# Rework of the Wo/FFN half of a raw-Bass transformer layer: FFN activations kept in float32r, weight residual splits moved to GpSimd, wider pipelining of the first layernorm, and new bank use in the down projection

A Trainium2 kernel in raw Bass, reviewed for correctness before it was run.

## The reference

~~~python
import numpy as np
import jax
import jax.numpy as jnp
def _softmax(x, axis=-1):
    return jax.nn.softmax(x, axis=axis)
def _gelu(x):
    return jax.nn.gelu(x, approximate=True)
def _silu(x):
    return jax.nn.silu(x)
def _sigmoid(x):
    return jax.nn.sigmoid(x)
def _layernorm(x, axis=-1, eps=1e-05):
    m = jnp.mean(x, axis=axis, keepdims=True)
    v = jnp.var(x, axis=axis, keepdims=True)
    return (x - m) / jnp.sqrt(v + eps)
def _scatter_add(tgt, idx, src, axis=0):
    return tgt.at[idx].add(src)
def _segment_sum(src, seg, n):
    return jax.ops.segment_sum(src, seg, n)
kernel_name = 'mk_seq_postln_d1_jaxref_r8_59decb'
def setup_inputs(seed: int=0):
    np.random.seed(seed)
    _w = jnp.asarray
    def _L0_attn_setup():
        import jax, jax.numpy as jnp
        import numpy as np
        B, T, D = (2, 256, 512)
        H, KVH = (32, 8)
        HD = D // H
        key = jax.random.key(seed)
        ks = jax.random.split(key, 5)
        s = 0.02
        return {'x': jax.random.normal(ks[0], (B, T, D), dtype=jnp.float32), 'Wq': jax.random.normal(ks[1], (D, D), dtype=jnp.float32) * s, 'bq': jnp.zeros((D,), dtype=jnp.float32), 'Wk': jax.random.normal(ks[2], (D, KVH * HD), dtype=jnp.float32) * s, 'bk': jnp.zeros((KVH * HD,), dtype=jnp.float32), 'Wv': jax.random.normal(ks[3], (D, KVH * HD), dtype=jnp.float32) * s, 'bv': jnp.zeros((KVH * HD,), dtype=jnp.float32), 'Wo': jax.random.normal(ks[4], (D, D), dtype=jnp.float32) * s, 'bo': jnp.zeros((D,), dtype=jnp.float32)}
    _L0_attn_in = _L0_attn_setup()
    def _L0_ffn_setup():
        import jax, jax.numpy as jnp
        import numpy as np
        HIDDEN = 512
        INTER = 1376
        def _ternary_quantize(w):
            scale = jnp.mean(jnp.abs(w))
            return jnp.clip(jnp.round(w / scale), -1.0, 1.0) * scale
        key = jax.random.key(seed)
        kx, kg, ku, kd = jax.random.split(key, 4)
        x = jax.random.normal(kx, (2, 256, HIDDEN), dtype=jnp.float32)
        w_gate = _ternary_quantize(jax.random.normal(kg, (INTER, HIDDEN), dtype=jnp.float32) * 0.02)
        w_up = _ternary_quantize(jax.random.normal(ku, (INTER, HIDDEN), dtype=jnp.float32) * 0.02)
        w_down = _ternary_quantize(jax.random.normal(kd, (HIDDEN, INTER), dtype=jnp.float32) * 0.02)
        return {'x': x, 'w_gate': w_gate, 'w_up': w_up, 'w_down': w_down}
    _L0_ffn_in = _L0_ffn_setup()
    _d = {'L0_attn_x': _L0_attn_in['x'], 'L0_attn_Wq': _L0_attn_in['Wq'], 'L0_attn_bq': _L0_attn_in['bq'], 'L0_attn_Wk': _L0_attn_in['Wk'], 'L0_attn_bk': _L0_attn_in['bk'], 'L0_attn_Wv': _L0_attn_in['Wv'], 'L0_attn_bv': _L0_attn_in['bv'], 'L0_attn_Wo': _L0_attn_in['Wo'], 'L0_attn_bo': _L0_attn_in['bo'], 'L0_ffn_w_gate': _L0_ffn_in['w_gate'], 'L0_ffn_w_up': _L0_ffn_in['w_up'], 'L0_ffn_w_down': _L0_ffn_in['w_down']}
    _x0 = _d['L0_attn_x']
    _d['L0_attn_x'] = jax.random.normal(jax.random.fold_in(jax.random.key(seed), 1), (4, 256, 512), dtype=_x0.dtype)
    del _x0
    return _d
def reference(L0_attn_x, L0_attn_Wq, L0_attn_bq, L0_attn_Wk, L0_attn_bk, L0_attn_Wv, L0_attn_bv, L0_attn_Wo, L0_attn_bo, L0_ffn_w_gate, L0_ffn_w_up, L0_ffn_w_down):
    def _L0_attn_ref(x, Wq, bq, Wk, bk, Wv, bv, Wo, bo):
        import jax, jax.numpy as jnp
        import numpy as np
        B, T, D = (2, 256, 512)
        H, KVH = (32, 8)
        HD = D // H
        b, t, d = x.shape
        h, kvh = (H, KVH)
        hd = d // h
        q = (x @ Wq + bq).reshape(b, t, h, hd).transpose(0, 2, 1, 3)
        k = (x @ Wk + bk).reshape(b, t, kvh, hd).transpose(0, 2, 1, 3)
        v = (x @ Wv + bv).reshape(b, t, kvh, hd).transpose(0, 2, 1, 3)
        rep = h // kvh
        k = jnp.repeat(k, rep, axis=1)
        v = jnp.repeat(v, rep, axis=1)
        scale = 1.0 / np.sqrt(hd).astype(np.float32)
        scores = jnp.einsum('bhqd,bhkd->bhqk', q, k) * scale
        mask = jnp.triu(jnp.full((t, t), -jnp.inf, dtype=scores.dtype), k=1)
        scores = scores + mask
        attn = jax.nn.softmax(scores, axis=-1)
        out = jnp.einsum('bhqk,bhkd->bhqd', attn, v)
        out = out.transpose(0, 2, 1, 3).reshape(b, t, d)
        out = out @ Wo + bo
        return out
    def _L0_ffn_ref(x, w_gate, w_up, w_down):
        import jax, jax.numpy as jnp
        import numpy as np
        HIDDEN = 512
        INTER = 1376
        def _ternary_quantize(w):
            scale = jnp.mean(jnp.abs(w))
            return jnp.clip(jnp.round(w / scale), -1.0, 1.0) * scale
        xf = x.astype(jnp.float32) / 128.0
        gate = jnp.einsum('bsh,ih->bsi', xf, w_gate)
        up = jnp.einsum('bsh,ih->bsi', xf, w_up)
        inter = jax.nn.silu(gate) * up
        inter_q = jnp.trunc(jnp.clip(inter * 128.0, -128.0, 127.0)).astype(jnp.int8)
        down = jnp.einsum('bsi,hi->bsh', inter_q.astype(jnp.float32), w_down)
        out = jnp.trunc(jnp.clip(down * 128.0, -128.0, 127.0)).astype(jnp.int8)
        return out
    x = L0_attn_x
    x = _layernorm(x + _L0_attn_ref(x, L0_attn_Wq, L0_attn_bq, L0_attn_Wk, L0_attn_bk, L0_attn_Wv, L0_attn_bv, L0_attn_Wo, L0_attn_bo), axis=-1)
    x = _layernorm(x + _L0_ffn_ref(x, L0_ffn_w_gate, L0_ffn_w_up, L0_ffn_w_down), axis=-1)
    return x
_drawn_inputs = setup_inputs
def setup_inputs(seed=0):
    import zlib
    import numpy as np
    out = dict(_drawn_inputs(seed))
    spreads = {'L0_attn_bq': (0.0, 0.8),
     'L0_attn_bk': (0.0, 0.8),
     'L0_attn_bv': (0.0, 0.1),
     'L0_attn_bo': (0.0, 0.1)}
    factors = {'L0_attn_Wq': 8.0, 'L0_attn_Wk': 8.0}
    for name, (base, spread) in spreads.items():
        noise = np.random.default_rng([zlib.crc32(name.encode()), seed]).standard_normal(out[name].shape)
        drawn = base * np.exp(spread * noise) if base else spread * noise
        out[name] = jnp.asarray(drawn.astype(out[name].dtype))
    for name, factor in factors.items():
        out[name] = (out[name] * factor).astype(out[name].dtype)
    return out
~~~

## The kernel before

This version passed the check below.

Parts that the change does not touch are left out, as marked.

~~~python
from contextlib import ExitStack
import concourse.bass as bass
from concourse import mybir
ALU = mybir.AluOpType
ACT = mybir.ActivationFunctionType
AX = mybir.AxisListType
F32 = mybir.dt.float32
F32R = mybir.dt.float32r
BF16 = mybir.dt.bfloat16
I16 = mybir.dt.int16
I32 = mybir.dt.int32
P = 128
BANK = 512
LN_EPS = 1e-5
MASKED = -1e30
ROUND_TO_INT = 1.5 * 2.0 ** 23
TRUNC_OFFSET = 0.5 - 2.0 ** -13
ABS_12_BITS = 0x7FFFF000
def layer(nc, xT, x_tok, w_qkv, b_qkv, w_o, b_o, w_gate_up, w_down, out):
    D, N = xT.shape
    T = 256
    HD = 16
    H = D // HD
    KV = (w_qkv.shape[1] - D) // 2 // HD
    REP = H // KV
    NB = N // T
    TT = N // P
    C = D // P
    I_TILES = w_down.shape[0]
    HALF = N // 2
    TTH = TT // 2
    STEPS = NB * KV
    SH = STEPS // 2
    UNIT = 4
    UH = UNIT * REP
    KVD = KV * HD
    QKV = D + 2 * KVD
    W4 = 4 * HD
    EXTRA = 3 * HD
    LAG2, LAGV, LAGT = 6, 7, 8
    SCALE = float(HD) ** -0.5
    assert REP == 4 and C == 4 and T == 2 * P and QKV == 768
    ctx = ExitStack()
    with ctx:
        def keep(name, shape, dt):
            return ctx.enter_context(nc.sbuf_tensor(name, shape, dt))
        def sem(name):
            return ctx.enter_context(nc.semaphore(name))
        bank = [ctx.enter_context(nc.psum_tensor(f"bank{i}", [P, BANK], F32)) for i in range(8)]
# ... lines 50 to 59 left out
        def in_turn(stack):
            return lambda name, shape, dt: stack.enter_context(nc.sbuf_tensor(name, shape, dt))
        with ExitStack() as first:
            sb = in_turn(first)
            o_tok = sb("o_tok", [P, TT, D], F32)
            with ExitStack() as attention:
# ... lines 66 to 74 left out
                QT = sb("QT", [P, H // 2, HALF], F32R)
# ... lines 76 to 90 left out
        with ExitStack() as ffn:
# ... lines 92 to 94 left out
            x1 = sb("x1", [P, TT, D], F32)
            gu_raw = sb("gate_up_raw", [P, 2, 2, C, P], F32)
            wd_raw = sb("w_down_raw", [P, 2, D], F32)
            guh = sb("gate_up_hi", [P, 2, 2, C, P], F32R)
            gul = sb("gate_up_lo", [P, 2, 2, C, P], F32R)
            oh = sb("oT_hi", [P, 2, C, P], F32R)
            ol = sb("oT_lo", [P, 2, C, P], F32R)
            y = sb("y", [P, 2, D], F32)
            x1h = sb("x1T_hi", [P, C, N], F32R)
            x1l = sb("x1T_lo", [P, C, N], F32R)
            inter_q = sb("inter_q", [P, I_TILES, N], BF16)
            inter_r = sb("inter_r", [P, 2, I_TILES, P], F32R)
            silu_g = sb("silu_g", [P, 2, BANK], F32)
            val = sb("val", [P, 2, BANK], F32)
            mag = sb("mag", [P, 2, BANK], F32)
            floor_mag = sb("floor_mag", [P, 2, BANK], I16)
            sign = sb("sign", [P, 2, BANK], BF16)
            q_int = sb("q_int", [P, 2, BANK], BF16)
        w_in = [sem(f"w_in{c}") for c in range(C)]
        x_in = [sem(f"x_in{c}") for c in range(C)]
        x2_in, bias_in, max_in, wo_in, x1_in = sem("x2_in"), sem("bias_in"), sem("max_in"), sem("wo_in"), sem("x1_in")
        raw_in = [sem("raw_in0"), sem("raw_in1")]
        stored = [sem("stored0"), sem("stored1")]
# ... lines 118 to 125 left out
        max_t, max_hi, max_lo = sem("max_t"), sem("max_hi"), sem("max_lo")
        st_done, exp_done, pv_done = sem("st_done"), sem("exp_done"), sem("pv_done")
        o_out, o_t, sum_inv, o_norm = sem("o_out"), sem("o_t"), sem("sum_inv"), sem("o_norm")
        wo_hi, wo_lo, x_bo = sem("wo_hi_s"), sem("wo_lo_s"), sem("x_bo")
        ot_done, ot_hi, ot_lo, wo_done = sem("ot_done"), sem("ot_hi"), sem("ot_lo"), sem("wo_done")
        y_done, var_done, std_done, x1_done = sem("y_done"), sem("var_done"), sem("std_done"), sem("x1_done")
        x1_t, x1_hi, x1_lo = sem("x1_t"), sem("x1_hi"), sem("x1_lo")
        gu_hi, gu_lo, wd_hi, wd_lo = sem("gu_hi"), sem("gu_lo"), sem("wd_hi"), sem("wd_lo")
        gate_done, up_done, silu_done, val_done = sem("gate_done"), sem("up_done"), sem("silu_done"), sem("val_done")
        sign_done, inter_done, inter_cast = sem("sign_done"), sem("inter_done"), sem("inter_cast")
        down_done, dval_done, dsign_done = sem("down_done"), sem("dval_done"), sem("dsign_done")
        var2_done, std2_done, out_done = sem("var2_done"), sem("std2_done"), sem("out_done")
        dve_step = sem("dve_step")
        STEPS_ALL = STEPS
        TR = H // 2 // 4 + KV // 4
        def at(s):
            return s // KV, s % KV, s // KV % (NB // 2)
        PAIRED = (I_TILES - 1) // 2
        def out_of_bank(copy, n, j, tok, done):
            src = bank[4 + n % 4][:, :].rearrange("p (k q) -> p k q", k=4)
            if j < H // 8:
                copy(QT[:, 4 * j:4 * j + 4, tok], src).then_inc(done, 1)
            else:
                g = 4 * (j - H // 8)
                copy(KTe[0:W4, g:g + 4, tok], src[0:W4])
                copy(KTo[W4:P, g:g + 4, tok], src[W4:P]).then_inc(done, 1)
        block = ctx.enter_context(nc.Block())
        @block.sync
        def _(sp):
# ... lines 155 to 172 left out
            for u in range(SH // UNIT):
                maxima(u)
            sp.wait_ge(stack_t, TR * TT)
            sp.dma_start(wo_raw[:, :, :], w_o.rearrange("(c p) n -> p c n", p=P)).then_inc(wo_in, 16)
            sp.dma_start(x1[:, :, :], x_tok.rearrange("(t p) d -> p t d", p=P)).then_inc(x1_in, 16)
            def weights(t, slot):
                sp.dma_start(gu_raw[:, slot], w_gate_up[t]).then_inc(raw_in[slot], 16)
                sp.dma_start(wd_raw[:, slot], w_down[t]).then_inc(raw_in[slot], 16)
            weights(0, 0)
            weights(1, 1)
# ... lines 183 to 189 left out
            for split in (gu_hi, gu_lo, wd_hi, wd_lo):
                sp.wait_ge(split, I_TILES - 2)
            weights(I_TILES - 1, 0)
            for tt in range(TT):
                sp.wait_ge(out_done, tt + 1)
                sp.dma_start(out[tt * P:(tt + 1) * P, :], y[:, tt % 2, :]).then_inc(stored[tt % 2], 16)
            for k in range(2):
                sp.wait_ge(stored[k], 16 * TT // 2)
        @block.gpsimd
        def _(pool):
            nc.gpsimd.memset(identity[:, :], 0.0).then_inc(zeroed, 1)
            nc.gpsimd.memset(identity_bf[:, :], 0.0).then_inc(zeroed, 1)
            nc.gpsimd.memset(later_keys[:, :, :], 0.0).then_inc(zeroed, 1)
            nc.gpsimd.memset(early_queries[:, :, :], 0.0).then_inc(zeroed, 1)
            pool.wait_ge(zeroed, 4)
            for m in (identity, identity_bf):
                nc.gpsimd.affine_select(out=m[:, :], in_=m[:, :], compare_op=ALU.not_equal, fill=1.0, base=0,
                                        pattern=[[-1, P]], channel_multiplier=1).then_inc(consts, 1)
            for m, sign_of_key in ((later_keys, -1), (early_queries, 1)):
                nc.gpsimd.affine_select(out=m[:, :, :], in_=m[:, :, :], compare_op=ALU.is_ge, fill=MASKED, base=0,
                                        pattern=[[0, REP], [sign_of_key, P]],
                                        channel_multiplier=-sign_of_key).then_inc(consts, 1)
            nc.gpsimd.memset(q_stack[:, :, :, EXTRA:W4], 0.0).then_inc(consts, 1)
            for j in range(2):
                nc.gpsimd.memset(k_stack[:, :, :, W4 * j + EXTRA:W4 * j + EXTRA + 2], 1.0).then_inc(consts, 1)
                nc.gpsimd.memset(k_stack[:, :, :, W4 * j + EXTRA + 2:W4 * (j + 1)], 0.0).then_inc(consts, 1)
            nc.gpsimd.memset(eps_col[:, :], LN_EPS).then_inc(consts, 1)
            pool.wait_ge(consts, 10)
            nc.gpsimd.memset(KTe[W4:P, :, :].bitcast(F32), 0.0).then_inc(consts, 1)
            pool.wait_ge(consts, 11)
            nc.gpsimd.memset(KTo[0:W4, :, :].bitcast(F32), 0.0).then_inc(consts, 1)
            pool.wait_ge(consts, 12)
            nc.gpsimd.memset(v_ones[:, :, :, HD:2 * HD], 1.0).then_inc(consts, 1)
            def stack_q_lo(tt):
                par = tt % 2
                pool.wait_ge(q_hi, tt + 1)
                q = qkv_rows[:, par, 0:D].rearrange("p (h d) -> p h d", d=HD)
                nc.gpsimd.tensor_tensor(q_stack[:, par, :, 2 * HD:EXTRA].bitcast(F32R), q,
                                        q_stack[:, par, :, 0:HD], ALU.subtract).then_inc(q_lo, 1)
            for half in range(2):
                for tt in range(TTH * half, TTH * (half + 1)):
                    stack_q_lo(tt)
            pool.wait_ge(x1_in, 16)
            pool.wait_ge(bias_in, 32)
            for tt in range(TT):
                nc.gpsimd.tensor_tensor(x1[:, tt, :], x1[:, tt, :], bo_rows[:, :], ALU.add).then_inc(x_bo, 1)
        @block.tensor
        def _(pe):
            def mm(out, lhsT, rhs, start, stop, shared=False):
                return nc.tensor.matmul(out, lhsT, rhs, start=start, stop=stop, skip_group_check=shared)
            def qkv(tt):
                tok = slice(tt % TTH * P, tt % TTH * P + P)
                for part, (cols, b, done, free) in enumerate((
                        (slice(0, D), bank[tt % 2], q_done, q_biased),
                        (slice(D, QKV), bank[2 + tt % 2], kv_done, kv_biased))):
                    if tt >= 2:
                        pe.wait_ge(free, tt - 1)
                    for c in range(C):
                        if part == 0:
# ... lines 249 to 251 left out
                            if tt % TTH == 0:
                                pe.wait_ge(x_hi, C * (tt // TTH) + c + 1)
                                pe.wait_ge(x_lo, C * (tt // TTH) + c + 1)
                        o = b[:, 0:cols.stop - cols.start]
                        mm(o, xh[:, c, tok], wh[:, c, cols], c == 0, False)
                        mm(o, xh[:, c, tok], wl[:, c, cols], False, False)
                        last = mm(o, xl[:, c, tok], wh[:, c, cols], False, c == C - 1)
                    last.then_inc(done, 1)
            def transpose_stacks(tt):
                par = tt % 2
                for j in range(TR):
# ... lines 263 to 269 left out
                    for k in range(4):
# ... lines 271 to 274 left out
                        last = nc.tensor.transpose(bank[4 + n % 4][:, k * P:(k + 1) * P], src, identity[:, :])
                    last.then_inc(stack_t, 1)
            def scores0(s):
                b, g, bh = at(s)
# ... lines 279 to 281 left out
                for j in range(REP):
                    last = mm(bank[0][:, j * P:(j + 1) * P], QT[:, 2 * g + j // 2, bh * T:bh * T + P],
                              (KTe, KTo)[j % 2][:, g, bh * T:bh * T + P], False, j == REP - 1, True)
                last.then_inc(s0_done, 1)
            def scores1(s):
                b, g, bh = at(s)
                if s % SH:
                    pe.wait_ge(max1, s)
                for a in range(2):
                    o = bank[1 + a][:, :].rearrange("p (h k) -> p h k", h=2)
                    mm(o[:, :, P:T], identity_bf[:, :], later_keys[:, 0:2, :], True, False, True)
                    for j in (2 * a, 2 * a + 1):
                        last = mm(o[:, j % 2, :], QT[:, 2 * g + j // 2, bh * T + P:bh * T + T],
                                  (KTe, KTo)[j % 2][:, g, bh * T:bh * T + T], False, j % 2 == 1, True)
                last.then_inc(s1_done, 1)
            def transpose_maxima(u):
                pe.wait_ge(max1, UNIT * (u + 1))
# ... lines 299 to 301 left out
                for qt in range(2):
                    last = nc.tensor.transpose(bank[7][0:UH, qt * P:(qt + 1) * P], neg_max[:, u % 2, qt, :], identity[:, :])
                last.then_inc(max_t, 1)
            def scores_t(s):
                b, g, bh = at(s)
                pe.wait_ge(max_in, 64 * (s // UNIT + 1))
                q = QT[:, 2 * g:2 * g + 2, bh * T:bh * T + T]
                for a, KT in enumerate((KTe, KTo)):
# ... lines 310 to 312 left out
                    mm(bank[3 + a][:, :].rearrange("p (h c q) -> p h c q", h=2, c=2)[:, :, 0, :], identity_bf[:, :],
                       early_queries[:, 0:2, :], False, True, True).then_inc(st_done, 1)
                if s % SH:
                    pe.wait_ge(exp_done, 3 * s)
                mm(bank[5][:, :], identity_bf[:, :], early_queries[:, :, :].rearrange("p h q -> p (h q)"), True, False, True)
                for a, KT in enumerate((KTe, KTo)):
                    last = mm(bank[5][:, a * T:(a + 1) * T], KT[:, g, bh * T + P:bh * T + T], q[:, :, P:T], False, a == 1, True)
                last.then_inc(st_done, 1)
            def pv(s):
                b, g, bh = at(s)
# ... lines 323 to 327 left out
                for j in range(REP):
                    last = mm(bank[6][32 * j:32 * j + 32, P:T], v_ones[:, 2 * b + 1, g, :], probs[:, s % 2, 1, j, :],
                              False, True, True)
                last.then_inc(pv_done, 1)
            o_transposed, max_transposed = [0], [0]
            def transpose_o(s):
                pe.wait_ge(o_out, s + 1)
                pe.wait_ge(max_lo, max_transposed[0])
                if s:
                    pe.wait_ge(o_norm, s)
                for qt in range(2):
                    last = nc.tensor.transpose(bank[7][:, qt * P:(qt + 1) * P], o_cols[:, s % 2, qt * P:(qt + 1) * P],
                                               identity[:, :])
                last.then_inc(o_t, 1)
                o_transposed[0] = s + 1
            pe.wait_ge(consts, 13)
            for half in range(2):
                t0, s0 = TTH * half, SH * half
                for tt in range(t0, t0 + TTH + 1):
                    if half and tt == t0:
                        pe.wait_ge(max0, s0)
                        pe.wait_ge(max1, s0)
                    if tt < t0 + TTH:
                        qkv(tt)
                    if half and tt == t0:
                        pe.wait_ge(exp_done, 3 * s0)
                        pe.wait_ge(o_norm, s0)
                    if tt > t0:
                        transpose_stacks(tt - 1)
                pe.wait_ge(t_act, TR // 2 * (t0 + TTH))
                pe.wait_ge(t_dve, TR // 2 * (t0 + TTH))
                pe.wait_ge(v_in, t0 + TTH)
                for li in range(SH + LAGT):
                    s = s0 + li
                    if li < SH:
                        scores0(s)
                    if li and li % UNIT == 0 and li <= SH:
# ... lines 365 to 374 left out
            def transpose_ot(tt):
                if tt >= 2:
                    pe.wait_ge(ot_lo, tt - 1)
                for c in range(C):
                    last = nc.tensor.transpose(bank[tt % 2][:, c * P:(c + 1) * P], o_tok[:, tt, c * P:(c + 1) * P],
                                               identity[:, :])
                last.then_inc(ot_done, 1)
            def project(tt):
                pe.wait_ge(ot_hi, tt + 1)
# ... lines 384 to 387 left out
                for c in range(C):
                    mm(o, oh[:, tt % 2, c, :], woh[:, c, :], c == 0, False)
                    mm(o, oh[:, tt % 2, c, :], wol[:, c, :], False, False)
                    last = mm(o, ol[:, tt % 2, c, :], woh[:, c, :], False, c == C - 1)
                last.then_inc(wo_done, 1)
            def transpose_x1(tt):
                pe.wait_ge(x1_done, tt + 1)
                if tt >= 2:
                    pe.wait_ge(x1_lo, tt - 1)
                for c in range(C):
                    last = nc.tensor.transpose(bank[4 + tt % 2][:, c * P:(c + 1) * P], x1[:, tt, c * P:(c + 1) * P],
                                               identity[:, :])
                last.then_inc(x1_t, 1)
            pe.wait_ge(o_norm, STEPS)
            pe.wait_ge(max0, STEPS)
            pe.wait_ge(max1, STEPS)
            pe.wait_ge(exp_done, 3 * STEPS)
            pe.wait_ge(wo_hi, C)
            pe.wait_ge(wo_lo, C)
            transpose_ot(0)
            for tt in range(TT + 2):
                if tt + 1 < TT:
                    transpose_ot(tt + 1)
                if tt < TT:
                    project(tt)
                if tt >= 2:
                    transpose_x1(tt - 2)
            def gate_up(k, unit):
                slot, tok = k // 2, slice(k % 2 * HALF, k % 2 * HALF + HALF)
                for m, (free, done) in enumerate(((silu_done, gate_done), (val_done, up_done))):
                    if unit is not None:
                        pe.wait_ge(free, unit - 3)
                    o = bank[2 * k + m][:, :]
                    for c in range(C):
                        mm(o, guh[:, slot, m, c, :], x1h[:, c, tok], c == 0, False)
                        mm(o, guh[:, slot, m, c, :], x1l[:, c, tok], False, False)
                        last = mm(o, gul[:, slot, m, c, :], x1h[:, c, tok], False, c == C - 1)
                    last.then_inc(done, 1)
            pe.wait_ge(x1_hi, TT)
            pe.wait_ge(x1_lo, TT)
            for k in range(4):
                if k % 2 == 0:
                    pe.wait_ge(gu_hi, k // 2 + 1)
                    pe.wait_ge(gu_lo, k // 2 + 1)
                gate_up(k, None)
            with pe.Fori(1, PAIRED) as i:
                for k in range(4):
                    if k % 2 == 0:
                        pe.wait_ge(gu_hi, 2 * i + (k // 2 + 1))
                        pe.wait_ge(gu_lo, 2 * i + (k // 2 + 1))
                    gate_up(k, 4 * i + k)
            pe.wait_ge(gu_hi, I_TILES)
            pe.wait_ge(gu_lo, I_TILES)
            for k in range(2):
                gate_up(k, 4 * PAIRED + k)
            pe.wait_ge(val_done, 2 * I_TILES)
            pe.wait_ge(silu_done, 2 * I_TILES)
            pe.wait_ge(wd_hi, I_TILES)
            pe.wait_ge(wd_lo, I_TILES)
            for tt in range(TT):
                pe.wait_ge(inter_cast, tt + 1)
                if tt >= 2:
                    pe.wait_ge(dval_done, tt - 1)
                for t in range(I_TILES):
                    mm(bank[tt % 2][:, :], inter_r[:, tt % 2, t, :], wdh[:, t, :], t == 0, False)
                    last = mm(bank[tt % 2][:, :], inter_r[:, tt % 2, t, :], wdl[:, t, :], False, t == I_TILES - 1)
                last.then_inc(down_done, 1)
        @block.scalar
        def _(act):
            def split_x(c, half):
                nc.scalar.copy(xh[:, c, :], x_raw[:, c, :]).then_inc(x_hi, 1)
            for c in range(C):
                act.wait_ge(w_in[c], 16)
                nc.scalar.copy(wh[:, c, :], w_raw[:, c, :]).then_inc(w_hi, 1)
                act.wait_ge(x_in[c], 16)
                split_x(c, 0)
            def stack_hi(tt):
# ... lines 465 to 467 left out
                else:
                    act.wait_ge(consts, 13)
                act.wait_ge(q_biased, tt + 1)
                q = qkv_rows[:, par, 0:D].rearrange("p (h d) -> p h d", d=HD)
# ... lines 472 to 483 left out
            def step(li, half):
# ... lines 485 to 500 left out
                if LAGV <= li < SH + LAGV:
                    e = s - LAGV
                    act.wait_ge(pv_done, e + 1)
                    if e >= 2:
                        act.wait_ge(o_t, e - 1)
                    nc.scalar.copy(o_cols[:, e % 2, :], bank[6][:, 0:T]).then_inc(o_out, 1)
            for half in range(2):
                t0 = TTH * half
# ... lines 509 to 513 left out
                for li in range(SH + LAGT):
                    step(li, half)
                    if half == 0 and 1 <= li <= C:
                        if li == 1:
                            act.wait_ge(x2_in, 16)
                            act.wait_ge(kv_done, TTH)
                        split_x(li - 1, 1)
                    if half == 1 and 1 <= li <= C:
                        if li == 1:
                            act.wait_ge(wo_in, 16)
                        nc.scalar.copy(woh[:, li - 1, :], wo_raw[:, li - 1, :]).then_inc(wo_hi, 1)
            def deviation(var, n, done):
                act.wait_ge(var, n + 1)
                nc.scalar.activation(std[:, n % 2:n % 2 + 1], mean_var[:, n % 2, 1:2], ACT.Sqrt,
                                     bias=eps_col[:, 0:1]).then_inc(done, 1)
            act.wait_ge(o_norm, STEPS)
            def split_gate_up(slot, free=None):
                if free is not None:
                    act.wait_ge(up_done, free)
                nc.scalar.copy(guh[:, slot], gu_raw[:, slot]).then_inc(gu_hi, 1)
            for tt in range(TT + 2):
                if tt < TT:
                    act.wait_ge(ot_done, tt + 1)
                    if tt >= 2:
                        act.wait_ge(wo_done, tt - 1)
                    nc.scalar.copy(oh[:, tt % 2].rearrange("p c q -> p (c q)"), bank[tt % 2][:, :]).then_inc(ot_hi, 1)
                if 1 <= tt < TT + 1:
                    deviation(var_done, tt - 1, std_done)
                if tt >= 2:
                    act.wait_ge(x1_t, tt - 1)
                    nc.scalar.copy(x1h[:, :, (tt - 2) * P:(tt - 1) * P],
                                   bank[4 + tt % 2][:, :].rearrange("p (c q) -> p c q", c=C)).then_inc(x1_hi, 1)
                if tt == 2:
                    act.wait_ge(raw_in[0], 32)
                    split_gate_up(0)
                if tt == 3:
                    act.wait_ge(raw_in[1], 32)
                    split_gate_up(1)
            def split_down(t, slot):
                nc.scalar.copy(wdh[:, t, :], wd_raw[:, slot, :]).then_inc(wd_hi, 1)
            def silu_sign(k, unit):
                act.wait_ge(gate_done, unit + 1)
                if not (isinstance(unit, int) and unit < 2):
                    act.wait_ge(inter_done, unit - 1)
                nc.scalar.activation(silu_g[:, k % 2, :], bank[2 * k][:, :], ACT.Silu, scale=1.0 / 128).then_inc(silu_done, 1)
                act.wait_ge(val_done, unit + 1)
                nc.scalar.activation(sign[:, k % 2, :], val[:, k % 2, :], ACT.Sign).then_inc(sign_done, 1)
            act.wait_ge(wo_done, TT)
            for t in range(2):
                split_down(t, t)
            for k in range(4):
                silu_sign(k, k)
                if k % 2:
                    act.wait_ge(raw_in[k // 2], 64)
                    split_gate_up(k // 2, k + 1)
                    split_down(k // 2 + 2, k // 2)
            with act.Fori(1, PAIRED - 1) as i:
                for k in range(4):
                    silu_sign(k, 4 * i + k)
                    if k % 2:
                        act.wait_ge(raw_in[k // 2], 32 * i + 64)
                        split_gate_up(k // 2, 4 * i + (k + 1))
                        split_down(2 * i + (k // 2 + 2), k // 2)
            for k in range(4):
                silu_sign(k, 4 * (PAIRED - 1) + k)
                if k == 1:
                    act.wait_ge(raw_in[0], 32 * (PAIRED + 1))
                    split_gate_up(0, 4 * (PAIRED - 1) + 2)
                    split_down(I_TILES - 1, 0)
            for k in range(2):
                silu_sign(k, 4 * PAIRED + k)
            def cast(tt):
                if tt == 0:
                    act.wait_ge(inter_done, 2 * I_TILES)
                if tt >= 2:
                    act.wait_ge(down_done, tt - 1)
                nc.scalar.copy(inter_r[:, tt % 2], inter_q[:, :, tt * P:(tt + 1) * P]).then_inc(inter_cast, 1)
            cast(0)
            cast(1)
            for tt in range(TT):
                act.wait_ge(dval_done, tt + 1)
                if tt >= 2:
                    act.wait_ge(var2_done, tt - 1)
                nc.scalar.activation(sign[:, tt % 2, :], val[:, tt % 2, :], ACT.Sign).then_inc(dsign_done, 1)
                if tt + 2 < TT:
                    cast(tt + 2)
                deviation(var2_done, tt, std2_done)
        @block.vector
        def _(dve):
            steps = [0]
            def then(ins, base=0):
                ins.then_inc(dve_step, 1)
                steps[0] += 1
                dve.wait_ge(dve_step, base + steps[0])
            def split_x(c, half):
                dve.wait_ge(x_hi, C * half + c + 1)
                nc.vector.tensor_tensor(xl[:, c, :], x_raw[:, c, :], xh[:, c, :].bitcast(F32), ALU.subtract).then_inc(x_lo, 1)
            for c in range(C):
                dve.wait_ge(w_hi, c + 1)
                nc.vector.tensor_tensor(wl[:, c, :], w_raw[:, c, :], wh[:, c, :].bitcast(F32), ALU.subtract).then_inc(w_lo, 1)
                split_x(c, 0)
            dve.wait_ge(bias_in, 32)
            dve.wait_ge(consts, 13)
            def bias_qkv(tt):
                par = tt % 2
# ... lines 619 to 631 left out
                nc.vector.tensor_tensor(blocks[:, :, 1:8:4, :].bitcast(F32R), k.unsqueeze(2).to_broadcast([P, KV, 2, HD]),
                                        blocks[:, :, 0:8:4, :], ALU.subtract).then_inc(k_lo, 1)
            def copy_stacks(tt):
                tok = slice(tt % TTH * P, tt % TTH * P + P)
# ... lines 636 to 639 left out
            def step(li, half):
# ... lines 641 to 650 left out
                if li and li % UNIT == 0 and li <= SH:
# ... lines 652 to 657 left out
                    nc.vector.tensor_tensor(max_rows[:, m % 2, 1, :], bank[7][0:UH, 0:T],
                                            max_rows[:, m % 2, 0, :].bitcast(F32), ALU.subtract).then_inc(max_lo, 1)
                if li < SH:
                    dve.wait_ge(s1_done, s + 1)
# ... lines 662 to 666 left out
                if li >= LAGT:
# ... lines 668 to 673 left out
                    nc.vector.tensor_tensor(
                        o_tok[:, 2 * b:2 * b + 2, g * REP * HD:(g + 1) * REP * HD].rearrange("p t (h d) -> p t h d", d=HD),
                        o[:, :, :, 0:HD], inv_sum[:, :, :].unsqueeze(3).to_broadcast([P, 2, REP, HD]),
                        ALU.mult).then_inc(o_norm, 1)
            for half in range(2):
                t0 = TTH * half
# ... lines 680 to 684 left out
                for li in range(SH + LAGT):
# ... lines 686 to 688 left out
                    if half == 1 and 1 <= li <= C:
                        dve.wait_ge(wo_hi, li)
                        nc.vector.tensor_tensor(wol[:, li - 1, :], wo_raw[:, li - 1, :], woh[:, li - 1, :].bitcast(F32),
                                                ALU.subtract).then_inc(wo_lo, 1)
            def moments(n, done):
                then(nc.vector.bn_stats(stats[:, :], y[:, n % 2, :]))
                nc.vector.bn_aggr(mean_var[:, n % 2, :], stats[:, :]).then_inc(done, 1)
            def normalise(dst, n, std_ready, done):
                dve.wait_ge(std_ready, n + 1)
                then(nc.vector.reciprocal(rstd[:, n % 2:n % 2 + 1], std[:, n % 2:n % 2 + 1]))
                nc.vector.tensor_scalar(dst, y[:, n % 2, :], mean_var[:, n % 2, 0:1], rstd[:, n % 2:n % 2 + 1],
                                        ALU.subtract, ALU.mult).then_inc(done, 1)
            def split_gate_up(slot, tile, free=None):
                dve.wait_ge(gu_hi, tile + 1)
                nc.vector.tensor_tensor(gul[:, slot], gu_raw[:, slot], guh[:, slot].bitcast(F32),
                                        ALU.subtract).then_inc(gu_lo, 1)
            for tt in range(TT + 2):
                if tt < TT:
                    dve.wait_ge(ot_hi, tt + 1)
                    nc.vector.tensor_tensor(ol[:, tt % 2].rearrange("p c q -> p (c q)"), bank[tt % 2][:, :],
                                            oh[:, tt % 2].rearrange("p c q -> p (c q)").bitcast(F32),
                                            ALU.subtract).then_inc(ot_lo, 1)
                if 1 <= tt < TT + 1:
                    n = tt - 1
                    dve.wait_ge(wo_done, n + 1)
                    dve.wait_ge(x_bo, n + 1)
                    nc.vector.tensor_tensor(y[:, n % 2, :], bank[2 + n % 2][:, :], x1[:, n, :], ALU.add).then_inc(y_done, 1)
                    dve.wait_ge(y_done, n + 1)
                    moments(n, var_done)
                    normalise(x1[:, n, :], n, std_done, x1_done)
                if tt >= 2:
                    n = tt - 2
                    dve.wait_ge(x1_hi, n + 1)
                    tok = slice(n * P, (n + 1) * P)
                    nc.vector.tensor_tensor(x1l[:, :, tok], bank[4 + n % 2][:, :].rearrange("p (c q) -> p c q", c=C),
                                            x1h[:, :, tok].bitcast(F32), ALU.subtract).then_inc(x1_lo, 1)
                if tt in (2, 3):
                    split_gate_up(tt - 2, tt - 2)
            def split_down(t, slot):
                dve.wait_ge(wd_hi, t + 1)
                nc.vector.tensor_tensor(wdl[:, t, :], wd_raw[:, slot, :], wdh[:, t, :].bitcast(F32),
                                        ALU.subtract).then_inc(wd_lo, 1)
            def floor_magnitude(k, base):
                then(nc.vector.tensor_scalar(mag[:, k, :].bitcast(I32), val[:, k, :].bitcast(I32), ABS_12_BITS, None,
                                             ALU.bitwise_and), base)
                then(nc.vector.tensor_scalar(floor_mag[:, k, :], mag[:, k, :], TRUNC_OFFSET, 128.0, ALU.subtract, ALU.min), base)
            def quantise(k, t, unit, base=0):
                dve.wait_ge(up_done, unit + 1)
                dve.wait_ge(silu_done, unit + 1)
                nc.vector.tensor_tensor(val[:, k % 2, :], silu_g[:, k % 2, :], bank[2 * k + 1][:, :], ALU.mult).then_inc(val_done, 1)
                dve.wait_ge(val_done, unit + 1)
                floor_magnitude(k % 2, base)
                dve.wait_ge(sign_done, unit + 1)
                then(nc.vector.tensor_tensor(q_int[:, k % 2, :], floor_mag[:, k % 2, :], sign[:, k % 2, :], ALU.mult), base)
                nc.vector.tensor_scalar(inter_q[:, t, k % 2 * HALF:(k % 2 + 1) * HALF], q_int[:, k % 2, :], 127.0, None,
                                        ALU.min).then_inc(inter_done, 1)
            for t in range(2):
                split_down(t, t)
            for k in range(4):
                quantise(k, k // 2, k)
                if k % 2:
                    split_gate_up(k // 2, k // 2 + 2)
                    split_down(k // 2 + 2, k // 2)
            before = steps[0]
            PER_PAIR = 4 * 3
            with dve.Fori(1, PAIRED - 1) as i:
                for k in range(4):
                    quantise(k, 2 * i + k // 2, 4 * i + k, PER_PAIR * i - PER_PAIR)
                    if k % 2:
                        split_gate_up(k // 2, 2 * i + (k // 2 + 2))
                        split_down(2 * i + (k // 2 + 2), k // 2)
            assert steps[0] == before + PER_PAIR
            steps[0] = before + PER_PAIR * (PAIRED - 2)
            for k in range(4):
                quantise(k, 2 * (PAIRED - 1) + k // 2, 4 * (PAIRED - 1) + k)
                if k == 1:
                    split_gate_up(0, I_TILES - 1)
                    split_down(I_TILES - 1, 0)
            for k in range(2):
                quantise(k, I_TILES - 1, 4 * PAIRED + k)
            for tt in range(TT):
                k = tt % 2
                dve.wait_ge(down_done, tt + 1)
                nc.vector.tensor_scalar(val[:, k, :], bank[k][:, :], 128.0, None, ALU.mult).then_inc(dval_done, 1)
                dve.wait_ge(dval_done, tt + 1)
                floor_magnitude(k, 0)
                dve.wait_ge(dsign_done, tt + 1)
                then(nc.vector.tensor_tensor(q_int[:, k, :], floor_mag[:, k, :], sign[:, k, :], ALU.mult))
                if tt >= 2:
                    dve.wait_ge(stored[k], 16 * (tt // 2))
                then(nc.vector.scalar_tensor_tensor(out=y[:, k, :], in0=q_int[:, k, :], scalar=127.0, in1=x1[:, tt, :],
                                                    op0=ALU.min, op1=ALU.add))
                moments(tt, var2_done)
                normalise(y[:, k, :], tt, std2_done, out_done)
def kernel(L0_attn_x, L0_attn_Wq, L0_attn_bq, L0_attn_Wk, L0_attn_bk, L0_attn_Wv, L0_attn_bv, L0_attn_Wo, L0_attn_bo,
# ... lines 784 to 812 left out
    args = [nc.dram_tensor(name, a.shape, mybir.dt.from_np(a.dtype), kind="ExternalInput").ap() for name, a in arrays.items()]
    args.append(nc.dram_tensor("out", x_tok.shape, mybir.dt.from_np(x_tok.dtype), kind="ExternalOutput").ap())
# ... lines 815 to 818 left out
~~~

## The change

The change takes work off ScalarE and VectorE and removes waits at phase boundaries. The quantised FFN activation is stored directly as float32r, so the cast copies go away. GpSimd computes the low parts of the gate/up and down weights. The first layernorm is spread over more pipeline steps. The down projection rotates through PSUM banks 4 to 7, so it can start while the last gate/up units are still being quantised.

~~~diff
--- before.py
+++ after.py
@@ -101,10 +101,9 @@
             ol = sb("oT_lo", [P, 2, C, P], F32R)
             y = sb("y", [P, 2, D], F32)
             x1h = sb("x1T_hi", [P, C, N], F32R)
             x1l = sb("x1T_lo", [P, C, N], F32R)
-            inter_q = sb("inter_q", [P, I_TILES, N], BF16)
-            inter_r = sb("inter_r", [P, 2, I_TILES, P], F32R)
+            inter_q = sb("inter_q", [P, I_TILES, N], F32R)
             silu_g = sb("silu_g", [P, 2, BANK], F32)
             val = sb("val", [P, 2, BANK], F32)
             mag = sb("mag", [P, 2, BANK], F32)
             floor_mag = sb("floor_mag", [P, 2, BANK], I16)
@@ -131,9 +130,9 @@
         y_done, var_done, std_done, x1_done = sem("y_done"), sem("var_done"), sem("std_done"), sem("x1_done")
         x1_t, x1_hi, x1_lo = sem("x1_t"), sem("x1_hi"), sem("x1_lo")
         gu_hi, gu_lo, wd_hi, wd_lo = sem("gu_hi"), sem("gu_lo"), sem("wd_hi"), sem("wd_lo")
         gate_done, up_done, silu_done, val_done = sem("gate_done"), sem("up_done"), sem("silu_done"), sem("val_done")
-        sign_done, inter_done, inter_cast = sem("sign_done"), sem("inter_done"), sem("inter_cast")
+        sign_done, inter_done = sem("sign_done"), sem("inter_done")
         down_done, dval_done, dsign_done = sem("down_done"), sem("dval_done"), sem("dsign_done")
         var2_done, std2_done, out_done = sem("var2_done"), sem("std2_done"), sem("out_done")
         dve_step = sem("dve_step")
         STEPS_ALL = STEPS
@@ -232,8 +231,21 @@
             pool.wait_ge(x1_in, 16)
             pool.wait_ge(bias_in, 32)
             for tt in range(TT):
                 nc.gpsimd.tensor_tensor(x1[:, tt, :], x1[:, tt, :], bo_rows[:, :], ALU.add).then_inc(x_bo, 1)
+            def split_lo(t, slot):
+                pool.wait_ge(gu_hi, t + 1)
+                nc.gpsimd.tensor_tensor(gul[:, slot], gu_raw[:, slot], guh[:, slot].bitcast(F32),
+                                        ALU.subtract).then_inc(gu_lo, 1)
+                pool.wait_ge(wd_hi, t + 1)
+                nc.gpsimd.tensor_tensor(wdl[:, t, :], wd_raw[:, slot, :], wdh[:, t, :].bitcast(F32),
+                                        ALU.subtract).then_inc(wd_lo, 1)
+            for t in range(2):
+                split_lo(t, t)
+            with pool.Fori(1, PAIRED) as i:
+                for k in range(2):
+                    split_lo(2 * i + k, k)
+            split_lo(I_TILES - 1, 0)
         @block.tensor
         def _(pe):
             def mm(out, lhsT, rhs, start, stop, shared=False):
                 return nc.tensor.matmul(out, lhsT, rhs, start=start, stop=stop, skip_group_check=shared)
@@ -339,9 +351,8 @@
                     last = nc.tensor.transpose(bank[7][:, qt * P:(qt + 1) * P], o_cols[:, s % 2, qt * P:(qt + 1) * P],
                                                identity[:, :])
                 last.then_inc(o_t, 1)
                 o_transposed[0] = s + 1
-            pe.wait_ge(consts, 13)
             for half in range(2):
                 t0, s0 = TTH * half, SH * half
                 for tt in range(t0, t0 + TTH + 1):
                     if half and tt == t0:
@@ -351,8 +362,10 @@
                         qkv(tt)
                     if half and tt == t0:
                         pe.wait_ge(exp_done, 3 * s0)
                         pe.wait_ge(o_norm, s0)
+                    if tt == 1:
+                        pe.wait_ge(consts, 13)
                     if tt > t0:
                         transpose_stacks(tt - 1)
                 pe.wait_ge(t_act, TR // 2 * (t0 + TTH))
                 pe.wait_ge(t_dve, TR // 2 * (t0 + TTH))
@@ -404,15 +417,15 @@
             pe.wait_ge(exp_done, 3 * STEPS)
             pe.wait_ge(wo_hi, C)
             pe.wait_ge(wo_lo, C)
             transpose_ot(0)
-            for tt in range(TT + 2):
+            for tt in range(TT + 3):
                 if tt + 1 < TT:
                     transpose_ot(tt + 1)
                 if tt < TT:
                     project(tt)
-                if tt >= 2:
-                    transpose_x1(tt - 2)
+                if tt >= 3:
+                    transpose_x1(tt - 3)
             def gate_up(k, unit):
                 slot, tok = k // 2, slice(k % 2 * HALF, k % 2 * HALF + HALF)
                 for m, (free, done) in enumerate(((silu_done, gate_done), (val_done, up_done))):
                     if unit is not None:
@@ -439,19 +452,22 @@
             pe.wait_ge(gu_hi, I_TILES)
             pe.wait_ge(gu_lo, I_TILES)
             for k in range(2):
                 gate_up(k, 4 * PAIRED + k)
-            pe.wait_ge(val_done, 2 * I_TILES)
-            pe.wait_ge(silu_done, 2 * I_TILES)
+            DOWN = (4, 5, 6, 7)
+            pe.wait_ge(val_done, 2 * I_TILES - 2)
             pe.wait_ge(wd_hi, I_TILES)
             pe.wait_ge(wd_lo, I_TILES)
             for tt in range(TT):
-                pe.wait_ge(inter_cast, tt + 1)
-                if tt >= 2:
-                    pe.wait_ge(dval_done, tt - 1)
+                if tt >= 4:
+                    pe.wait_ge(dval_done, tt - 3)
+                tok = slice(tt * P, (tt + 1) * P)
+                o = bank[DOWN[tt % 4]][:, :]
                 for t in range(I_TILES):
-                    mm(bank[tt % 2][:, :], inter_r[:, tt % 2, t, :], wdh[:, t, :], t == 0, False)
-                    last = mm(bank[tt % 2][:, :], inter_r[:, tt % 2, t, :], wdl[:, t, :], False, t == I_TILES - 1)
+                    if tt % TTH == 0 and t >= I_TILES - 2:
+                        pe.wait_ge(inter_done, 2 * t + 1 + tt // TTH)
+                    mm(o, inter_q[:, t, tok], wdh[:, t, :], t == 0, False)
+                    last = mm(o, inter_q[:, t, tok], wdl[:, t, :], False, t == I_TILES - 1)
                 last.then_inc(down_done, 1)
         @block.scalar
         def _(act):
             def split_x(c, half):
@@ -530,26 +546,24 @@
             def split_gate_up(slot, free=None):
                 if free is not None:
                     act.wait_ge(up_done, free)
                 nc.scalar.copy(guh[:, slot], gu_raw[:, slot]).then_inc(gu_hi, 1)
-            for tt in range(TT + 2):
+            for tt in range(TT + 4):
                 if tt < TT:
                     act.wait_ge(ot_done, tt + 1)
                     if tt >= 2:
                         act.wait_ge(wo_done, tt - 1)
                     nc.scalar.copy(oh[:, tt % 2].rearrange("p c q -> p (c q)"), bank[tt % 2][:, :]).then_inc(ot_hi, 1)
+                if tt >= 4:
+                    n = tt - 4
+                    act.wait_ge(x1_t, n + 1)
+                    nc.scalar.copy(x1h[:, :, n * P:(n + 1) * P],
+                                   bank[4 + n % 2][:, :].rearrange("p (c q) -> p c q", c=C)).then_inc(x1_hi, 1)
                 if 1 <= tt < TT + 1:
                     deviation(var_done, tt - 1, std_done)
-                if tt >= 2:
-                    act.wait_ge(x1_t, tt - 1)
-                    nc.scalar.copy(x1h[:, :, (tt - 2) * P:(tt - 1) * P],
-                                   bank[4 + tt % 2][:, :].rearrange("p (c q) -> p c q", c=C)).then_inc(x1_hi, 1)
-                if tt == 2:
-                    act.wait_ge(raw_in[0], 32)
-                    split_gate_up(0)
-                if tt == 3:
-                    act.wait_ge(raw_in[1], 32)
-                    split_gate_up(1)
+                if tt in (2, 3):
+                    act.wait_ge(raw_in[tt - 2], 32)
+                    split_gate_up(tt - 2)
             def split_down(t, slot):
                 nc.scalar.copy(wdh[:, t, :], wd_raw[:, slot, :]).then_inc(wd_hi, 1)
             def silu_sign(k, unit):
                 act.wait_ge(gate_done, unit + 1)
@@ -581,23 +595,13 @@
                     split_gate_up(0, 4 * (PAIRED - 1) + 2)
                     split_down(I_TILES - 1, 0)
             for k in range(2):
                 silu_sign(k, 4 * PAIRED + k)
-            def cast(tt):
-                if tt == 0:
-                    act.wait_ge(inter_done, 2 * I_TILES)
-                if tt >= 2:
-                    act.wait_ge(down_done, tt - 1)
-                nc.scalar.copy(inter_r[:, tt % 2], inter_q[:, :, tt * P:(tt + 1) * P]).then_inc(inter_cast, 1)
-            cast(0)
-            cast(1)
             for tt in range(TT):
                 act.wait_ge(dval_done, tt + 1)
                 if tt >= 2:
                     act.wait_ge(var2_done, tt - 1)
                 nc.scalar.activation(sign[:, tt % 2, :], val[:, tt % 2, :], ACT.Sign).then_inc(dsign_done, 1)
-                if tt + 2 < TT:
-                    cast(tt + 2)
                 deviation(var2_done, tt, std2_done)
         @block.vector
         def _(dve):
             steps = [0]
@@ -697,13 +701,9 @@
                 dve.wait_ge(std_ready, n + 1)
                 then(nc.vector.reciprocal(rstd[:, n % 2:n % 2 + 1], std[:, n % 2:n % 2 + 1]))
                 nc.vector.tensor_scalar(dst, y[:, n % 2, :], mean_var[:, n % 2, 0:1], rstd[:, n % 2:n % 2 + 1],
                                         ALU.subtract, ALU.mult).then_inc(done, 1)
-            def split_gate_up(slot, tile, free=None):
-                dve.wait_ge(gu_hi, tile + 1)
-                nc.vector.tensor_tensor(gul[:, slot], gu_raw[:, slot], guh[:, slot].bitcast(F32),
-                                        ALU.subtract).then_inc(gu_lo, 1)
-            for tt in range(TT + 2):
+            for tt in range(TT + 4):
                 if tt < TT:
                     dve.wait_ge(ot_hi, tt + 1)
                     nc.vector.tensor_tensor(ol[:, tt % 2].rearrange("p c q -> p (c q)"), bank[tt % 2][:, :],
                                             oh[:, tt % 2].rearrange("p c q -> p (c q)").bitcast(F32),
@@ -714,21 +714,16 @@
                     dve.wait_ge(x_bo, n + 1)
                     nc.vector.tensor_tensor(y[:, n % 2, :], bank[2 + n % 2][:, :], x1[:, n, :], ALU.add).then_inc(y_done, 1)
                     dve.wait_ge(y_done, n + 1)
                     moments(n, var_done)
-                    normalise(x1[:, n, :], n, std_done, x1_done)
-                if tt >= 2:
-                    n = tt - 2
+                if 2 <= tt < TT + 2:
+                    normalise(x1[:, tt - 2, :], tt - 2, std_done, x1_done)
+                if tt >= 4:
+                    n = tt - 4
                     dve.wait_ge(x1_hi, n + 1)
                     tok = slice(n * P, (n + 1) * P)
                     nc.vector.tensor_tensor(x1l[:, :, tok], bank[4 + n % 2][:, :].rearrange("p (c q) -> p c q", c=C),
                                             x1h[:, :, tok].bitcast(F32), ALU.subtract).then_inc(x1_lo, 1)
-                if tt in (2, 3):
-                    split_gate_up(tt - 2, tt - 2)
-            def split_down(t, slot):
-                dve.wait_ge(wd_hi, t + 1)
-                nc.vector.tensor_tensor(wdl[:, t, :], wd_raw[:, slot, :], wdh[:, t, :].bitcast(F32),
-                                        ALU.subtract).then_inc(wd_lo, 1)
             def floor_magnitude(k, base):
                 then(nc.vector.tensor_scalar(mag[:, k, :].bitcast(I32), val[:, k, :].bitcast(I32), ABS_12_BITS, None,
                                              ALU.bitwise_and), base)
                 then(nc.vector.tensor_scalar(floor_mag[:, k, :], mag[:, k, :], TRUNC_OFFSET, 128.0, ALU.subtract, ALU.min), base)
@@ -741,36 +736,25 @@
                 dve.wait_ge(sign_done, unit + 1)
                 then(nc.vector.tensor_tensor(q_int[:, k % 2, :], floor_mag[:, k % 2, :], sign[:, k % 2, :], ALU.mult), base)
                 nc.vector.tensor_scalar(inter_q[:, t, k % 2 * HALF:(k % 2 + 1) * HALF], q_int[:, k % 2, :], 127.0, None,
                                         ALU.min).then_inc(inter_done, 1)
-            for t in range(2):
-                split_down(t, t)
             for k in range(4):
                 quantise(k, k // 2, k)
-                if k % 2:
-                    split_gate_up(k // 2, k // 2 + 2)
-                    split_down(k // 2 + 2, k // 2)
             before = steps[0]
             PER_PAIR = 4 * 3
             with dve.Fori(1, PAIRED - 1) as i:
                 for k in range(4):
                     quantise(k, 2 * i + k // 2, 4 * i + k, PER_PAIR * i - PER_PAIR)
-                    if k % 2:
-                        split_gate_up(k // 2, 2 * i + (k // 2 + 2))
-                        split_down(2 * i + (k // 2 + 2), k // 2)
             assert steps[0] == before + PER_PAIR
             steps[0] = before + PER_PAIR * (PAIRED - 2)
             for k in range(4):
                 quantise(k, 2 * (PAIRED - 1) + k // 2, 4 * (PAIRED - 1) + k)
-                if k == 1:
-                    split_gate_up(0, I_TILES - 1)
-                    split_down(I_TILES - 1, 0)
             for k in range(2):
                 quantise(k, I_TILES - 1, 4 * PAIRED + k)
             for tt in range(TT):
                 k = tt % 2
                 dve.wait_ge(down_done, tt + 1)
-                nc.vector.tensor_scalar(val[:, k, :], bank[k][:, :], 128.0, None, ALU.mult).then_inc(dval_done, 1)
+                nc.vector.tensor_scalar(val[:, k, :], bank[4 + tt % 4][:, :], 128.0, None, ALU.mult).then_inc(dval_done, 1)
                 dve.wait_ge(dval_done, tt + 1)
                 floor_magnitude(k, 0)
                 dve.wait_ge(dsign_done, tt + 1)
                 then(nc.vector.tensor_tensor(q_int[:, k, :], floor_mag[:, k, :], sign[:, k, :], ALU.mult))
~~~

## The check

The check is the build for the chip, then a run in the instruction-level simulator with its race detector on. The run must end, and the outputs must be finite and agree with the reference within bounds. The ways it can end:

A. it passes
B. a data race: two accesses to the same memory (SBUF, PSUM or DRAM) that nothing orders, a PSUM bank conflict among them
C. a semaphore race: a wait that different increments can meet, or an increment or clear that is not ordered with a wait and can change what the wait sees
D. deadlock or hang: instructions wait on each other for ever, whether the build finds the cycle, the simulator stops, or the run times out
E. NaN or inf turns up in an output or on the way
F. wrong values: finite, but they differ from the reference by more than the check allows
G. a read of memory that was never written or still holds another tile's data, or an access out of bounds
H. the build refuses the kernel: no space, an operand or instruction that the hardware rules do not allow, or a check of the builder such as low-precision accumulation
I. the chip stops the program with an error

## The review, before the run

Sizes used: TT=8, TTH=4, I_TILES=11, PAIRED=5, so 22 gate/up units.

**Least trusted: `y` in the Wo loop.** `normalise` now runs one VectorE iteration after `moments`. At iteration tt it reads `y[(tt-2)%2]`. Iteration tt+1 writes `y[tt%2]`, the same slot, through `nc.vector.tensor_tensor(y[:, n % 2, :], ...)`.
- No wait proves that the `tensor_scalar` has finished. `wo_done` and `ot_hi` do not depend on that `x1_done`.
- Both accesses are VectorE instructions in program order, with at least one other VectorE instruction (`ol` or `x1l`) between them. It is write-after-read, not read-after-write.
- The Trainium skill's VectorE page reports stale data for same-engine read-after-write, and every such pair here has a wait. Only a detector that also wants a wait for same-engine write-after-read would object.

**Other layernorm buffers.**
- `stats`: the `y_done` wait falls between `bn_aggr(n)` and `bn_stats(n+1)`.
- `mean_var[n%2]`: `normalise(n-2)` precedes `bn_aggr(n)`, with the `y_done` and `dve_step` waits between.
- `std[n%2]`: ScalarE writes it after `var_done` n+1, which follows the reciprocal of n-2.

**Wo loop deadlock.**
- PE trip tt does OT(tt+1), project(tt), X(tt-3).
- ScalarE does oh(tt), x1h(tt-4), deviation(tt-1).
- VectorE does ol(tt), y(tt-1), normalise(tt-2), x1l(tt-4).
- X(tt-3) needs normalise(tt-3) and x1l(tt-5), both in VectorE trip tt-1. x1h(tt-4) needs X from PE trip tt-1. No cycle.
- The tails cover n=7: X at PE trip 10, normalise at 9, x1h and x1l at 11.
- Banks 4 and 5 are reused only after `x1_lo` n-1.

**GpSimd splits.**
- `split_lo` covers t=0,1, then 2..9 from `Fori(1, 5)`, then 10. That gives 11 increments each of `gu_lo` and `wd_lo`.
- Overwriting `gul[slot]` is safe: `gu_hi` t+1 comes after ScalarE's `up_done` wait for the slot's previous tile.
- The `guh` rewrite is safe: PE waits `gu_lo` before raising `up_done`. The raw slots reload only after SP waits on all four split semaphores.
- Pool stalls at `wd_hi` 1 until ScalarE leaves its loop. Only `wo_done` TT stands in the way there, so `gu_lo` 2 follows and PE unit 2 proceeds.
- GpSimd already wrote float32r in `stack_q_lo`. It touches no PSUM here.
- `wdl` writes follow `wo_done` TT through `wd_hi`, so earlier buffers underneath are dead.

**Down projection.**
- `val_done` ≥ 20 means units 0..19 have been multiplied out. VectorE waits `silu_done` first, so ScalarE is also done with banks 4 and 6. Units 20 and 21 use banks 0..3.
- Since VectorE completes in order, `val_done` 20 also covers the `inter_q` writes of units 0..18, hence tiles 0..8 in both halves. An existing pattern relies on this: the uncounted `KTe` copy before the counted `KTo` copy.
- Explicit waits `2 * t + 1 + tt // TTH` give 19 and 21 for tt=0, then 20 and 22 for tt=4. These match unit 2t+half.
- Bank reuse: `dval_done` ≥ tt-3 frees tt-4's bank. VectorE reads `bank[4 + tt % 4]`, the same mapping.
- Dropping `silu_done` 22 is harmless, because PE never writes banks 0..3 again.
- ScalarE's first final `sign` write waits `dval_done` 1, which follows the last use of `sign` in quantise.

**Startup.** `consts` 13 is now waited before `transpose_stacks(0)`, the first use of `identity`. `qkv(0)` and `qkv(1)` use only x and w splits. Masks, `KTe` and `KTo` come later.

**Space.** `inter_q` becomes 45056 B. Removing `inter_r` makes the net growth 11264 B per partition. The visible FFN tensors total 153600 B. With `wdh` and `wdl` (45056 B) that is 198656 B, plus about 5 KB of constants by estimate. The Trainium skill's SBUF page gives roughly 208 KiB usable, so it fits unless the omitted lines hold much more.

**Numerics.** Values are integers within ±128, exact in float32r. The products and their order are unchanged. Residual subtraction is the same operation on another engine.

**VectorE step counts.** Three `then` calls per `quantise` remain, so `PER_PAIR` = 12 and the assert hold.

Chances: A 74, B 12, C 2, D 3, E 1, F 2, G 1, H 4, I 1.

Forecast: A

## The result

The version failed with a data race.

~~~text
RaceCondition: Single-core race (core 0)
WRITE(y) without proper synchronization with prior op READ(y) which is DVE instruction #267, but this WRITE is only synchronized with DVE instructions through #266.
Prior Instruction I-3926 : DVE TensorScalarPtr wait:S[dve_step]>=3 out=[dt.float32@x1_set:[[4096, 128], [1, 512]]] in=[dt.float32@y_set:[[1024, 128], [1, 512]], dt.float32@mean_var_set:[[4, 128], [1, 1]], dt.float32@rstd_set:[[2, 128], [1, 1]]] op0=AluOpType.subtract reverse0=False op1=AluOpType.mult reverse1=False apply_transpose=False is_tensor_scalar_addr=False is_scalar_tensor_tensor=False is_tensor_tensor_scan=False negate_second_output=False  update:S[x1_done]++1
Current Instruction I-3931 : DVE TensorTensor wait:S[x_bo]>=3 out=[dt.float32@y_set:[[1024, 128], [1, 512]]] in=[dt.float32@bank2_set:[[512, 128], [1, 512]], dt.float32@x1_set+1024:[[4096, 128], [1, 512]]] op=AluOpType.add  update:S[y_done]++1
~~~

## The repair

A later version passed the same check. Against the failing version:

~~~diff
--- before.py
+++ after.py
@@ -706,18 +706,20 @@
                 if tt < TT:
                     dve.wait_ge(ot_hi, tt + 1)
                     nc.vector.tensor_tensor(ol[:, tt % 2].rearrange("p c q -> p (c q)"), bank[tt % 2][:, :],
                                             oh[:, tt % 2].rearrange("p c q -> p (c q)").bitcast(F32),
                                             ALU.subtract).then_inc(ot_lo, 1)
                 if 1 <= tt < TT + 1:
                     n = tt - 1
                     dve.wait_ge(wo_done, n + 1)
                     dve.wait_ge(x_bo, n + 1)
+                    if n >= 2:
+                        dve.wait_ge(x1_done, n - 1)
                     nc.vector.tensor_tensor(y[:, n % 2, :], bank[2 + n % 2][:, :], x1[:, n, :], ALU.add).then_inc(y_done, 1)
                     dve.wait_ge(y_done, n + 1)
                     moments(n, var_done)
                 if 2 <= tt < TT + 2:
                     normalise(x1[:, tt - 2, :], tt - 2, std_done, x1_done)
                 if tt >= 4:
                     n = tt - 4
                     dve.wait_ge(x1_hi, n + 1)
                     tok = slice(n * P, (n + 1) * P)
~~~

## Why

**The fault.** The change splits `moments` and `normalise` over two VectorE trips. Before, `normalise(x1[:, n, :], n, std_done, x1_done)` followed `moments(n, var_done)` in the same trip. After it, `normalise(x1[:, tt - 2, :], tt - 2, std_done, x1_done)` runs after `moments` of token tile tt-1. `y` still has two slots, indexed `n % 2`.

**Which pair collides.** The prior instruction writes `x1_set` at offset 0 and reads `y_set` at offset 0. It is therefore the `tensor_scalar` of `normalise` for n=0, in trip tt=2.
- Its wait `S[dve_step]>=3` agrees. The first `then` is `bn_stats` of n=0 in trip 1, the second is `bn_stats` of n=1 in trip 2, and the third is the reciprocal of n=0 in trip 2.
- The current instruction waits `S[x_bo]>=3` and reads `bank2` and `x1_set+1024`. It is the `y` write of n=2, in trip tt=3, into the same slot 0.

**Why nothing orders them.** The last wait on VectorE's own progress before that write is `dve_step` 3. It covers the reciprocal, which the message's numbers match as #266. The `tensor_scalar` after it, #267, raises only `x1_done`, and VectorE never waits on `x1_done`.

The waits between the two accesses do not lead back to it either:
- `ot_hi` 4 comes from `transpose_ot(3)`, which PE issues in its trip 2.
- `wo_done` 3 comes from `project(2)`, also in PE trip 2.
- `x_bo` 3 comes from GpSimd.

PE first waits for `x1_done` 1 in `transpose_x1(0)`, in its trip 3, after all of these. The same holds for every n from 2 to 7: `wo_done` n+1 comes from PE trip n, and `transpose_x1(n-2)` runs in PE trip n+1. The tool reported the first pair; the later ones follow from the code (not run separately).

**Why the earlier version passed.** There, `normalise(0)` sat in trip 1, ahead of the `y` write of n=1 in trip 2. The line `dve.wait_ge(y_done, n + 1)` after that write waited on a later VectorE instruction. That covered the `tensor_scalar` of n=0 before slot 0 was written in trip 3. The change moved the read behind this wait without adding another.

**The repair.** The two added lines are the whole repair:
- `dve.wait_ge(x1_done, n - 1)` waits for the increment raised by exactly the `tensor_scalar` that last read slot `n % 2`, the one in `normalise` of n-2. This is a real completion order between reader and writer, and it does not merely silence the check.
- `if n >= 2:` skips the first two tiles, whose slots have no earlier reader in this loop.

The wait cannot block for ever on program order alone. The increment it needs comes from VectorE's previous trip, earlier in the same stream.

Nothing else differs, and the repaired version passed the whole check. The GpSimd splits, the float32r `inter_q`, the down projection on banks 4 to 7, the moved `consts` wait and the later `transpose_x1` therefore needed no change to pass.

**Not settled.** The run stopped at the race, so it does not show whether any value would have come out wrong. Giving `y` a third slot would be another possible cure (not run).

## On a chip

No harm on a chip is shown. The Trainium skill's VectorE page (DVE Perf Modes) says the flush between operations is no data-visibility fence and reports stale data for same-engine read-after-write, but it measures no write-after-read; here the reader comes first in an in-order queue, with another VectorE instruction between it and the writer. The checker's objection is certain, and harm on silicon looks unlikely but is untested.

## The review in hindsight

The review found the exact pair and put it first: "No wait proves that the `tensor_scalar` has finished. `wo_done` and `ot_hi` do not depend on that `x1_done`." Both statements are right and amount to the tool's message.

It then closed the suspicion with "It is write-after-read, not read-after-write" and "Only a detector that also wants a wait for same-engine write-after-read would object". That the detector does not want one was assumed and not checked. The result was 12 for B against 74 for A.

The code gave that assumption no support. In the version that passed, this same pair was covered: `normalise(n-2)` came before the `y` write of n-1 and its `dve.wait_ge(y_done, n + 1)`. The review's own notes on `stats` and `mean_var` also name a wait between each old read and the next write on VectorE. The `y` slot was the only one of the pairs it listed with no such wait, and the change itself had moved the read behind the wait that used to cover it. An intervening VectorE instruction is not a wait.

The rest of the review (GpSimd counts, bank rotation, `inter_done` thresholds, the absence of a deadlock) agrees with the repaired version passing.

## What to carry to other kernels

When a change moves an instruction to a later pipeline step, list the waits its old position put between it and the next write to the same slot, and check that one which covers the old access still lies between them. In hand-synchronised code under this race detector, program order on VectorE did not count as ordering a read before a later write of the same bytes; look for a semaphore wait between them that covers the read. A reviewer who has shown that no wait or explicit drain orders a VectorE read and a later VectorE write of the same bytes should expect this check to report a race, although both are on the same engine.
